# A change to a kernel

A Trainium2 kernel in raw Bass. Each change is traced through the code before it is run; then its result is given, and at the end why.

## The inputs

From the reference program:

~~~python
kernel_name = 'mk_audio_tower_d2_tok_audfeat256_r4_0ecc2e'
~~~

The reference program's inputs, by name, type and shape:

~~~text
x: float32 [8, 4, 750]
L0_tok_conv_w: float32 [9, 4, 4, 3]
L0_tok_conv_b: float32 [9, 4]
L0_tok_bn_gamma: float32 [9, 4]
L0_tok_bn_beta: float32 [9, 4]
L0_tok_bn_mean: float32 [9, 4]
L0_tok_bn_var: float32 [9, 4]
L0_tok_out_w: float32 [64, 4, 1]
L0_tok_out_b: float32 [64]
L0_attn_Q: float32 [8, 32, 64]
L0_attn_K: float32 [8, 32, 64]
L0_attn_VO: float32 [8, 64, 64]
L0_ffn_gate_w: float32 [64, 8]
L0_ffn_gate_b: float32 [8]
L0_ffn_w1: float32 [8, 64, 256]
L0_ffn_b1: float32 [8, 256]
L0_ffn_w2: float32 [8, 256, 64]
L0_ffn_b2: float32 [8, 64]
L1_attn_pos_phases: float32 [4096, 32]
L1_attn_window_deltas: float32 [5]
L1_attn_mc_w: float32 [64, 64]
L1_attn_mc_b: float32 [64]
L1_attn_hop_w1: float32 [96, 64]
L1_attn_hop_b1: float32 [64]
L1_attn_hop_w2: float32 [64, 132]
L1_attn_hop_b2: float32 [132]
L1_attn_cpe_w: float32 [64, 32]
L1_attn_cpe_b: float32 [32]
L1_attn_ve_w: float32 [64, 64]
L1_attn_ve_b: float32 [64]
L1_attn_kce_w: float32 [64, 64]
L1_attn_kce_b: float32 [64]
L1_attn_ksk_w1: float32 [128, 64]
L1_attn_ksk_b1: float32 [64]
L1_attn_ksk_w2: float32 [64, 32]
L1_attn_ksk_b2: float32 [32]
L1_attn_sg_w1: float32 [64, 32]
L1_attn_sg_b1: float32 [32]
L1_attn_sg_w2: float32 [32, 1]
L1_attn_sg_b2: float32 [1]
L1_attn_ln_g: float32 [64]
L1_attn_ln_b: float32 [64]
L1_attn_out_w: float32 [64, 64]
L1_attn_out_b: float32 [64]
L1_ffn_router_w1: float32 [64, 32]
L1_ffn_router_b1: float32 [32]
L1_ffn_router_w2: float32 [32, 6]
L1_ffn_router_b2: float32 [6]
L1_ffn_expert_w1: float32 [6, 64, 64]
L1_ffn_expert_b1: float32 [6, 64]
L1_ffn_expert_w2: float32 [6, 64, 64]
L1_ffn_expert_b2: float32 [6, 64]
L1_ffn_expert_w3: float32 [6, 64, 64]
L1_ffn_expert_b3: float32 [6, 64]
~~~

## The kernel

This version passes the check below. Parts that the changes do not touch are left out, as marked.

~~~python
from contextlib import ExitStack
import concourse.bass as bass
import numpy as np
from concourse import mybir
F32 = mybir.dt.float32
BF16 = mybir.dt.bfloat16
U32 = mybir.dt.uint32
ALU = mybir.AluOpType
ACT = mybir.ActivationFunctionType
AX = mybir.AxisListType.X
B, CIN, L, D = 8, 4, 750, 64
NP, NJ, R = 4, 6, 125
NT, NG = NP * NJ, NP * NJ * 2
HALF = L // 2
NB, KT = 9, 3
NS, SEG = 3, 250
HEADS, QR = 8, 32
# ... lines 18 to 21 left out
PH, PP, WN = 4, 32, 5
E1 = 6
EPS = 1e-5
PI_IN = 3.1415925
# ... lines 26 to 34 left out
def build(nc, t, out):
    with ExitStack() as ctx:
# ... lines 37 to 55 left out
        trig = sb("trig", [R, 2, NJ * PP + WN])
# ... lines 57 to 112 left out
        QA, at = view(0, [2, HEADS, L], BF16)
        QB, at = view(at, [2, HEADS, L], BF16)
        KA, at = view(at, [2, HEADS, L], BF16)
        KB, at = view(at, [2, HEADS, L], BF16)
# ... lines 117 to 153 left out
        TC, at = view(at, [NG, PH, PP], parts=R)
        TK, at = view(at, [NT, 2, 2, PP], parts=R)
        SC, _ = view(0, [NG, PH, PP], parts=R)
        SK, _ = view(6144, [NT, 2, 2, PP], parts=R)
        QF, _ = view(9216, [8, 2 * R])
        QQ = TC.rearrange("r g h p -> r g (h p)")
        FF = SC.rearrange("r g h p -> r g (h p)")
# ... lines 161 to 172 left out
        GA, at = view(at, [6, NG], parts=R)
# ... lines 174 to 176 left out
        HT, _ = view(t_end + L, [2, HALF])
# ... lines 178 to 181 left out
        H1, at = view(at, [4, HALF])
# ... lines 183 to 192 left out
        S = {}
# ... lines 194 to 197 left out
        sem(*[f"{what}{k}" for k in range(4) for what in ("centred", "squared", "variance", "rstd", "normed")])
        sem("dve_chain", "act_chain", "pool_chain")
        sem("zeroed", "dma_conv", "dma_weights", "consts", "w96", "conv_w", "bn_var", "bn_rstd",
            "conv_x", "vo_ready", "xbuf_zero",
# ... lines 202 to 208 stand in the diff
            "cosines", "prod", "vsum", "uv", "qf_ready", "ff", "state", "h_pre", "lnx",
            "route1", "route1_ex", "h4", "stored")
        gathered = [S["gathered0"], S["gathered1"], S["gathered2"], S["gathered3"]]
# ... lines 212 to 223 left out
            return bank[k % 8], free[k % 8]
        def emptied(eng, name):
            k = jobs[name]
# ... lines 227 to 232 stand in the diff
            return ap.unsqueeze(1).to_broadcast([ap.shape[0], n, ap.shape[1]])
        taps = []
        for i in range(NB):
            mm = [(2, 0, 0, SEG, 0)]
            for tap, shift in ((1, 2 ** i), (0, 2 ** (i + 1))):
                q, r = divmod(shift, SEG)
                if q < NS:
                    mm.append((tap, q, r, SEG, 0))
                if q + 1 < NS and r:
                    mm.append((tap, q + 1, 0, r, SEG - r))
# ... lines 243 to 261 stand in the diff
                back.append(("masked", x - 1))
            if 2 <= x < NT + 2:
                back.append(("retrieved", x - 2))
            for p in range(NP):
                k = x - NJ * (p + 1) - 2
                if 0 <= k <= 10 and k not in (3, 9):
                    back.append((("centre", "variance", "normalize", "", "transpose", "product",
                                  "centre", "variance", "normalize", "", "transpose")[k], 2 + k // 6, p))
            if x == 9:
                back.append(("room", 0))
# ... lines 272 to 275 left out
        for b in range(B):
            if b == 1:
                lns += [(1, 3), (1, 3 + NP)]
            if b:
                lns.append((2, b - 1))
        lns.append((2, B - 1))
        ln_at = {x: k for k, x in enumerate(lns)}
        def ring_jobs(n, c):
            found = []
            if n + 2 < NU:
                found += [("score", n + 2, 4 * c + i) for i in range(4)]
            if c == 1 and n + 1 < NU:
                found.append(("shift", n + 1))
            b, hp = divmod(n, 4)
            if hp < 2 and b + 1 < B and c >= 2:
                found.append(("proj", b + 1, hp, (c - 2) // 2, c % 2))
            k = 6 * hp + c - 2
            if b > 0 and 0 <= k < 12:
                found.append(("out", b - 1, k // 2, k % 2))
            if b < 2 and hp == 2 and c < 2:
                found.append(("xt", 1, b + 2, c))
# ... lines 297 to 300 left out
        def side_jobs(n, c):
            b, hp = divmod(n, 4)
            found = []
            if b < 2 and hp < 2 and c in (2, 4):
                found.append(("ln_mean" if c == 2 else "ln_std", 1, b + 2 + NP * hp))
            if b > 0:
                if hp == 2 and c in (3, 4):
                    found.append(("ln_mean" if c == 3 else "ln_std", 2, b - 1))
                if hp == 3 and c in (2, 3):
                    found.append(("choose" if c == 2 else "weigh", b - 1))
            if b > 1:
                if hp == 0 and c == 2:
                    found.append(("slots", b - 2))
# ... lines 314 to 321 stand in the diff
        after += [("out", b, j, h) for j in range(NJ) for h in range(2)]
        after += [("ln_mean", 2, b), ("ln_std", 2, b), ("xt", 2, b, 0), ("xt", 2, b, 1), ("logits", b), ("choose", b),
                  ("weigh", b), ("pos", b), ("slots", b)] + [("scatter", b, j) for j in range(NJ)]
        order = before + [x for n in range(NU) for c in range(6) for x in ring_jobs(n, c) + side_jobs(n, c)] + after
        on_ring = ("proj", "score", "shift", "out", "xt", "logits", "pos")
        ring_at = {x: k for k, x in enumerate(y for y in order if y[0] in on_ring)}
        nproj = {x: k for k, x in enumerate(y for y in order if y[0] == "proj")}
        ring_bank = [bank[0], bank[1]]
        st_bank = [[bank[2], bank[3]], [bank[4], bank[5]]]
# ... lines 331 to 333 left out
        for qk, name in enumerate(("L0_attn_Q", "L0_attn_K")):
            prep.append((qload[:, qk, :, 64:128], t[name].rearrange("(g h) r d -> (h r) g d", g=2)))
        for h2 in range(2):
            rowsl = slice(64 * h2, 64 * h2 + 64)
            vo = t["L0_attn_VO"].rearrange("(hp h) d e -> h d hp e", h=2)[h2]
            prep.append((voload[rowsl, 0, :, :], vo))
            prep.append((voload[rowsl, 1, :, :], t["L0_attn_VO"].rearrange("(hp h) d e -> h d hp e", h=2)[h2, 63]
                       .partition_broadcast(64)))
        for a in range(2):
            r = slice(64 * a, 64 * a + 64)
# ... lines 344 to 380 left out
        def _(pe):
# ... lines 382 to 445 left out
            def ring(job):
# ... lines 447 to 451 left out
                if kind == "proj":
                    _, b, g, qk, th = job
# ... lines 454 to 458 left out
                elif kind == "score":
                    _, n, i = job
                    b, hp = divmod(n, 4)
                    h2, j, half = i // 12, i // 2 % 6, i % 2
# ... lines 463 to 472 left out
                elif kind == "xt":
                    _, k_, b, h = job
                    p = b % NP
                    pe.wait_ge(S["lnb_done"], ln_at[(k_, b + NP if k_ == 1 else b)] + 1)
# ... lines 477 to 487 left out
                elif kind == "pos":
                    b = job[1]
                    pe.wait_ge(S["onehot"], b + 1)
                    pe.wait_ge(S["onehot_sum"], b + 1)
                    pe.matmul(ps[0:R, 0:NJ * E0], triu[0:R, 0:R], OH, start=True, stop=False)
                    last = pe.matmul(ps[0:R, 0:NJ * E0], ones[0:R, 0:R], SO[:, 0:NJ, :], start=False, stop=True)
                else:
                    _, b, j, h = job
                    for i in range(2):
                        hp = 2 * h + i
                        if j == 0 and i == 0:
                            pe.wait_ge(S["ctx_out"], 2 * (4 * b + 2 * h + 2))
# ... lines 500 to 523 stand in the diff
                if th == 0:
                    pe.wait_ge(S["exp_done"], 12 * n + 2 * c + 2)
                    if c == 0:
                        pe.wait_ge(S["v_ready"], p + 1)
                if c == 0 and n:
                    pe.wait_ge(S["ctx_out"], 2 * n - 1 + th)
                for h2 in range(2):
                    last = pe.matmul(ctx_bank[th][64 * h2:64 * h2 + 64, 0:HALF], XN[:, p, c, a, :],
                                     PR[:, (2 * c + h2) % 4, th * HALF:(th + 1) * HALF],
                                     start=(c == 0), stop=(c == 5), tile_position=(0, 64 * h2))
                if th == 1:
                    last.then_inc(S["pv_done"], 1)
            for job in before:
                ring(job)
# ... lines 538 to 557 stand in the diff
            for job in after:
                if job in ring_at:
                    ring(job)
            pe.wait_ge(S["xb_loaded"], 16 * 8)
# ... lines 562 to 568 left out
            def expert_in(e):
                emptied(pe, ("xbt", e, 0))
                emptied(pe, ("xbt", e, 1))
# ... lines 572 to 577 left out
            def expert_out(e):
                for a in range(2):
                    for fh in range(2):
                        for nn in range(2):
                            emptied(pe, ("h1", e, a, fh, nn))
# ... lines 583 to 608 left out
            def hidden(p):
                for h in range(2):
                    emptied(pe, ("xt", 1, p, h))
                for th in range(2):
                    cols = slice(p * L + th * HALF, p * L + (th + 1) * HALF)
                    for name, w in (("hop", W["hop1"]), ("sg", W["sg1"])):
                        ps, done = take(pe, (name, p, th))
                        pe.matmul(ps[0:w.shape[1], 0:HALF], w, XT[:, cols], start=True, stop=True).then_inc(done, 1)
# ... lines 617 to 619 left out
                    pe.matmul(ps[:, 0:HALF], W["ksk1"], XT[:, cols], start=True, stop=False)
                    pe.matmul(ps[:, 0:HALF], W["ksm"], CX[:, cols], start=False, stop=True).then_inc(done, 1)
            def tokens(p):
                for th in range(2):
                    emptied(pe, ("ksk", p, th))
                pe.wait_ge(S["hop_act"], 2 * (p + 1))
                for i in range(NJ * p, NJ * p + NJ):
                    cols = slice(i * R, (i + 1) * R)
                    ps, done = take(pe, ("tok", i))
                    pe.matmul(ps[0:R, 0:320], XT[:, cols], W["wta"], start=True, stop=True)
                    pe.matmul(ps[0:R, 320:384], KG[:, cols], W["ksk2"], start=True, stop=True)
                    pe.matmul(ps[0:R, 384:386], SG[0:64, cols], W["sg2"][0:64, :], start=True, stop=True)\
                        .then_inc(done, 1)
                    ps, done = take(pe, ("ao", i))
                    pe.matmul(ps[0:R, 0:264], HG[:, cols], W["hop2"], start=True, stop=True).then_inc(done, 1)
            for kind, p in front:
                if kind == "transpose":
                    transposes(1, xn_tile, p, S["normed1"])
                elif kind == "hidden":
                    hidden(p)
                elif kind == "tokens":
                    tokens(p)
            pe.wait_ge(S["gate"], 1)
            for name, m in (("gcum", triu), ("gtot", ones)):
                ps, done = take(pe, name)
                pe.matmul(ps[0:R, 0:NG], m[0:R, 0:R], GA[:, 0, :], start=True, stop=True).then_inc(done, 1)
            def features(x):
# ... lines 647 to 652 stand in the diff
                    pe.transpose(ps[:, R:2 * R], FF[:, 2 * x + a, :], ident[0:R, 0:R]).then_inc(done, 1)
            def masked(x):
                p, j = divmod(x, NJ)
                g = 2 * x
                for k in range(2):
                    ps, done = take(pe, ("sm", x, k))
                    for a in range(2):
                        if k == 0:
                            emptied(pe, ("qf", x, a))
# ... lines 662 to 664 left out
                if j < NJ - 1:
                    ps, done = take(pe, ("state", x))
                    for a in range(2):
                        last = pe.matmul(ps[:, a * 128:(a + 1) * 128], FF[:, g + a, :],
                                         CV[:, g // 2, a].rearrange("r c d -> r (c d)"), start=True, stop=True)
                    last.then_inc(done, 1)
            def retrieved(x):
                p, j = divmod(x, NJ)
                g = 2 * x
                emptied(pe, ("sm", x, 0))
                emptied(pe, ("sm", x, 1))
# ... lines 676 to 710 left out
            for p in range(NP):
                emptied(pe, ("xt", 3, p, 0))
                emptied(pe, ("xt", 3, p, 1))
                for th in range(2):
                    cols = slice(p * L + th * HALF, p * L + (th + 1) * HALF)
                    ps, done = take(pe, ("rh", p, th))
                    pe.matmul(ps[0:64, 0:HALF], W["rw1"], XT[:, cols], start=True, stop=True).then_inc(done, 1)
# ... lines 718 to 731 left out
            def layer2(x):
# ... lines 733 to 735 left out
                pe.matmul(ps[:, 0:HALF], e2w[:, ep, :], H1[:, x % 4, :], start=True, stop=True).then_inc(done, 1)
# ... lines 737 to 758 left out
        def _(sp):
# ... lines 760 to 778 left out
            for job in order:
                if job[0] == "proj" and job[4] == 1:
                    _, b, g, qk, th = job
                    dma = S["qk_dma0"] if g == 0 else S["qk_dma1"]
                    sp.wait_ge(S["split3"], nproj[job] + 1)
                    if b >= 2:
                        sp.wait_ge(S["st_done"], 48 * (b - 1))
                    for arr, terms in (((QA, (0, 0, 1)), (QB, (0, 2, 1))), ((KA, (0, 1, 0)), (KB, (2, 0, 1))))[qk]:
                        for s, term in enumerate(terms):
                            sp.dma_start(arr[32 * s:32 * s + 32, b % 2, 4 * g:4 * g + 4, :],
                                         SP[:, qk, term, :]).then_inc(dma, 16)
                if job[0] == "shift":
# ... lines 791 to 793 left out
                    for term in range(3):
                        dst = QB[96 + term:97 + term, b % 2, 2 * hp:2 * hp + 2, :]
                        sp.dma_start(dst.rearrange("o h (j r) -> o (h j) r", r=R), MT[12 * term:12 * term + 12, n % 2, 0:R])\
                            .then_inc(S["shift_dma"], 16)
# ... lines 798 to 831 left out
        def _(pool):
# ... lines 833 to 877 left out
            def rstd(k, p):
                pool.wait_ge(S[f"variance{k}"], p + 1)
                pool.tensor_tensor(lnst[:, 3, p, :], lnst[:, 2, p, :], mhalf[0:R, 0:2 * NJ], ALU.pow)\
                    .then_inc(S[f"rstd{k}"], 1)
# ... lines 882 to 884 left out
            for a in range(2):
                pool.memset(KB[96:99, a], 1.0).then_inc(S["kb_ones"], 1)
                pool.wait_ge(S["kb_ones"], a + 1)
# ... lines 888 to 894 left out
            for job in order:
                kind = job[0]
                if kind == "proj":
                    _, b, g, qk, th = job
                    q = nproj[job]
                    cols = slice(th * HALF, (th + 1) * HALF)
# ... lines 901 to 904 left out
                elif kind == "score" and job[2] == 23:
                    n = job[1]
                    pool.wait_ge(S["mx_neg"], n + 1)
                    if n >= 2:
                        pool.wait_ge(S["ring_full"], ring_at[("shift", n - 2)] + 1)
# ... lines 910 to 918 left out
                elif kind == "ln_mean":
                    k, b = ln_at[job[1:3]], job[2]
                    p, a = b % NP, b // NP
                    pool.wait_ge(S["lnb_sum"], k + 1)
# ... lines 923 to 925 left out
                    pool.tensor_tensor(XSQ, x, x, ALU.mult).then_inc(S["lnb_x"], 1)
                elif kind == "ln_std":
                    k, b = ln_at[job[1:3]], job[2]
                    p, a = b % NP, b // NP
                    pool.wait_ge(S["lnb_ssq"], k + 1)
# ... lines 931 to 933 left out
                    pool.tensor_tensor(x, x, over(lnb[:, 3, :], NJ, D), ALU.mult).then_inc(S["lnb_done"], 1)
                elif kind == "choose":
# ... lines 936 to 942 left out
                    ins.then_inc(S["onehot_sum"], 1)
                elif kind == "slots":
                    b = job[1]
                    tiles = slice(NJ * b, NJ * b + NJ)
                    pool.wait_ge(S["pos_ready"], b + 1)
                    link(pool.tensor_scalar(kept, pos, float(CAP), None, ALU.is_le))
                    link(pool.tensor_tensor(pk[:, tiles], prob[:, tiles], kept, ALU.mult))
# ... lines 950 to 953 left out
                    link(pool.tensor_copy(slot_in[:, tiles], sx))
                    link(pool.tensor_scalar(sy, pos, float(CAP), -1.0, ALU.min, ALU.add))
                    link(pool.tensor_tensor(sy, sy, sl, ALU.add))
                    link(pool.tensor_copy(slot_out[:, tiles], sy))
# ... lines 958 to 967 left out
                if job == after[NJ]:
                    pool.wait_ge(S["st_done"], 12 * NU)
                    pool.memset(w1p, 0.0).then_inc(S["late_zero"], 1)
                    pool.wait_ge(S["late_zero"], 1)
            pool.memset(big[:, 0, :], 1.0e4)
# ... lines 973 to 980 stand in the diff
                            out=YG[:, i, :], out_offset=None, in_=ybuf,
                            in_offset=bass.IndirectOffsetOnAxis(ap=slot_out[:, g:g + 1], axis=0),
                            bounds_check=E0 * ROWS - 1, oob_is_err=False).then_inc(gathered[p], 16)
            def residual(p):
                pool.wait_ge(S["normed1"], p + 1)
                link(pool.tensor_tensor(pairs(H, p), pairs(H, p), pairs(XN, p), ALU.add))
                pool.tensor_tensor(pairs(H, p), pairs(H, p), rows(bias[0:R, OB:OB + D], 2 * NJ), ALU.add)\
                    .then_inc(S["h_pre"], 1)
# ... lines 989 to 1000 stand in the diff
            link(pool.tensor_tensor(GA[:, 5, :], GA[:, 4, :], mhalf[0:R, 0:NG], ALU.pow))
            link(pool.tensor_scalar(GA[:, 5, :], GA[:, 5, :], RS, None, ALU.mult))
            def chunk(q):
                p = q // 3
                g = slice(4 * q, 4 * q + 4)
                tiles = slice(2 * q, 2 * q + 2)
                pool.wait_ge(S["cosines"], 2 * (p + 1))
# ... lines 1008 to 1010 left out
                cc, sc = (x[:, g].rearrange("r g h p -> r (g h) p") for x in (TC, SC))
                wa, wb = (over(WA[:, i, 16 * q:16 * q + 16], 16, PP) for i in range(2))
                p2, p3 = (PT[:, q % 2, i].rearrange("r g h p -> r (g h) p") for i in (2, 3))
                pool.tensor_tensor(p2, sc, wa, ALU.mult)
                link(pool.tensor_tensor(p3, cc, wb, ALU.mult))
                pool.tensor_tensor(p2, p2, p3, ALU.add).then_inc(S["vsum"], 1)
# ... lines 1017 to 1032 stand in the diff
                kind, x = event[0:2]
                if kind == "chunk":
                    chunk(x)
                elif kind == "variance":
                    rstd(x, event[2])
                elif kind == "normalize" and x == 2:
# ... lines 1039 to 1050 left out
        def _(act):
            for i in range(NB):
# ... lines 1053 to 1056 left out
                if i == 4:
                    for qk in range(2):
                        for a in range(2):
                            ps, done = filled(act, ("qkp", qk, a))
                            act.wait_ge(S["zeroed"], 2)
                            act.activation(qkp[:, a, qk, :].rearrange("p (g r h) -> p g h r", g=2, h=4),
                                           ps[:, 0:256].rearrange("p (g h r) -> p g h r", g=2, h=4), ACT.Copy)\
                               .then_inc(done, 1)
                if i == 5:
                    ps, done = filled(act, "kcet")
                    act.activation(W["kcet"][0:64, 0:64], ps[0:64, 0:64], ACT.Copy)
                    act.activation(W["kcet"][0:64, 64:128], ps[0:64, 0:64], ACT.Copy).then_inc(done, 1)
# ... lines 1069 to 1085 left out
            act.activation(trig[:, 1, :], phases, ACT.Sin).then_inc(S["trig_done"], 1)
            act.activation(trig[:, 0, :], trig[:, 0, :], ACT.Sin, bias=halfpi[0:R, :], scale=-1.0)\
               .then_inc(S["trig_done"], 1)
            def squares(k, p, src):
                act.wait_ge(S[f"centred{k}"], p + 1)
                i = p % 2 if k < 2 else k - 2
                if p >= (2 if k < 2 else 1):
                    act.wait_ge(S[f"variance{k}"], p - 1 if k < 2 else p)
# ... lines 1094 to 1105 left out
            def split1(job):
                _, b, g, qk, th = job
# ... lines 1108 to 1113 left out
                act.activation(SP[:, qk, 0, th * HALF:(th + 1) * HALF], ring_bank[k % 2][:, 0:HALF], ACT.Copy,
                               scale=(0.125 if qk == 0 else 1.0)).then_inc(S["split1"], 1)
            def exp_(n, c, h2):
                x = 12 * n + 2 * c + h2
                act.wait_ge(S["st_done"], x + 1)
                if x >= 4:
                    act.wait_ge(S["pv_done"], x // 2 - 1)
                act.activation(PR[:, x % 4, :].rearrange("r (h c) -> r h c", h=2),
                               psum[0:R, 2 + 2 * h2:4 + 2 * h2, 0:HALF], ACT.Exp).then_inc(S["exp_done"], 1)
# ... lines 1123 to 1149 left out
            def copy_out(name, dst):
                ps, done = filled(act, name)
                k = jobs[name]
                act.activation(dst, ps[0:dst.shape[0], 0:dst.shape[1]], ACT.Copy).then_inc(done, 1)
# ... lines 1154 to 1170 left out
            for kind, p in front:
                if kind == "centre":
# ... lines 1173 to 1175 left out
                elif kind == "hidden":
                    for th in range(2):
                        cols = slice(p * L + th * HALF, p * L + (th + 1) * HALF)
                        emptied(act, ("hop", p, th))
                        act.activation(HG[:, cols], HT[:, th, :], ACT.Gelu).then_inc(S["hop_act"], 1)
                        for name, dst, b_, w in (("sg", SG, W["sgb1"], 64), ("ksk", KG, W["kb"], 128)):
# ... lines 1182 to 1209 stand in the diff
                    if x >= 4:
                        k = jobs[("ret", x - 4)]
                        act.wait_ge(full[k % 8], k // 8 + 1)
                    act.activation(QF[:, (2 * x + a) % 8, :], ps[:, 0:2 * R], ACT.Copy).then_inc(done, 1)
# ... lines 1214 to 1223 stand in the diff
                elif kind == "centre":
                    p = event[2]
                    src = xn_flat(p) if x == 3 else CO[:, NJ * p:NJ * p + NJ, :].rearrange("r j d -> r (j d)")
# ... lines 1227 to 1229 left out
            for p in range(NP):
                for th in range(2):
                    name = ("rh", p, th)
                    ps, done = filled(act, name)
                    act.activation(RH[0:64, p * L + th * HALF:p * L + (th + 1) * HALF], ps[0:64, 0:HALF], ACT.Relu,
# ... lines 1235 to 1241 left out
            def hidden_out(layer, x):
                a, p, th, ep = units1[x]
                name = (f"l{layer}", x)
                dst = H1[:, x % 4, :] if layer == 1 else H2[:, ep, p * L + th * HALF:p * L + (th + 1) * HALF]
                b_ = (W["e1b"] if layer == 1 else W["e2b"])[:, ep:ep + 1]
                ps, done = filled(act, name)
                act.activation(dst, ps[:, 0:HALF], ACT.Relu, bias=b_).then_inc(done, 1)
# ... lines 1249 to 1254 left out
        def _(dve):
# ... lines 1256 to 1316 left out
            def centre(k, p, src, dst):
# ... lines 1318 to 1321 left out
            def variance(k, p):
# ... lines 1323 to 1325 left out
                dve.tensor_scalar(lnst[:, 2, p, :], lnst[:, 0, p, :], 1.0 / D, EPS, ALU.mult, ALU.add)\
                   .then_inc(S[f"variance{k}"], 1)
            def normalize(k, p, dst):
                dve.wait_ge(S[f"rstd{k}"], p + 1)
# ... lines 1330 to 1338 left out
            for job in order:
# ... lines 1340 to 1343 left out
                if job[0] == "score":
                    _, n, i = job
                    dve.reduce_max(MX[:, n % 2, i:i + 1], ps[0:R, 0:HALF], AX).then_inc(S["ring_free"], 1)
# ... lines 1347 to 1352 left out
                elif job[0] == "proj":
                    _, b, g, qk, th = job
# ... lines 1355 to 1361 left out
                elif job[0] == "shift":
                    n = job[1]
                    if n >= 2:
                        dve.wait_ge(S["shift_dma"], 48 * (n - 1))
# ... lines 1366 to 1376 left out
                elif job[0] == "choose":
                    link(dve.reduce_max(mx, LG, AX))
                    dve.tensor_tensor(LD, LG, over(mx, NJ, E0), ALU.subtract).then_inc(S["route_ld"], 1)
# ... lines 1380 to 1382 left out
                    dve.tensor_tensor(OH, rows(iota8, NJ), over(im, NJ, E0), ALU.is_equal).then_inc(S["onehot"], 1)
                elif job[0] == "pos":
# ... lines 1385 to 1390 left out
                    dve.reciprocal(prob[:, NJ * b:NJ * b + NJ], sums).then_inc(S["pos_ready"], 1)
                elif job[0] == "ln_mean":
                    b = job[2]
                    if job[1] == 2:
                        dve.wait_ge(S["att_h"], NJ * (b + 1))
                    dve.reduce_sum(lnb[:, 0, :], H[:, b % NP, :, b // NP, :], AX).then_inc(S["lnb_sum"], 1)
                elif job[0] == "ln_std":
                    dve.wait_ge(S["lnb_x"], ln_at[job[1:3]] + 1)
                    dve.reduce_sum(lnb[:, 2, :], XSQ, AX).then_inc(S["lnb_ssq"], 1)
                elif job[0] == "out":
# ... lines 1401 to 1406 left out
                    if h == 1:
                        dve.wait_ge(S["ring_free"], k + 1)
                        link(dve.reduce_sum(OR, OT.rearrange("r h d -> r d h"), AX))
                        dve.tensor_tensor(H[:, p, j, a, :], H[:, p, j, a, :], OR, ALU.add).then_inc(S["att_h"], 1)
            dve.wait_ge(S["att_h"], NJ * B)
# ... lines 1412 to 1429 left out
            def routed(p):
                dve.wait_ge(gathered[p], 16 * 12)
# ... lines 1432 to 1443 left out
            def running_mean(p):
                for h in range(2):
                    emptied(dve, ("xt", 1, p, h))
                cols = slice(p * L, (p + 1) * L)
                link(dve.tensor_tensor_scan(CX[:, cols], ones[:, 0:1].to_broadcast([128, L]), XT[:, cols], 0.0,
                                            ALU.mult, ALU.add))
                dve.tensor_tensor(CX[:, cols], CX[:, cols], pos1, ALU.mult).then_inc(S["cx"], 1)
# ... lines 1451 to 1473 left out
            for kind, p in front:
# ... lines 1475 to 1489 left out
                elif kind == "tokens":
# ... lines 1491 to 1499 left out
            dve.tensor_tensor(WE, over(WS, G4, WN), rows(hdl, G4), ALU.mult).then_inc(S["warg"], 1)
            dve.wait_ge(S["wexp"], 1)
            for i in range(2):
                link(dve.tensor_tensor(WX, WE, rows(trig[:, i, NJ * PP:], G4), ALU.mult))
# ... lines 1504 to 1514 left out
            link(dve.tensor_copy(GA[:, 2, :], ps2[0:R, 0:NG]))
            dve.sem_inc(done2, 1)
            tot, pre = (GA[:, i, :].rearrange("r (p j a) -> r p j a", p=NP, a=2) for i in (2, 3))
            link(dve.memset(GA[:, 3, :], 0.0))
            for j in range(1, NJ):
                link(dve.tensor_tensor(pre[:, :, j, :], pre[:, :, j - 1, :], tot[:, :, j - 1, :], ALU.add))
# ... lines 1521 to 1532 stand in the diff
                dve.wait_ge(S["cosines"], 2 * (p + 1))
                cc, sc = (x[:, g].rearrange("r g h p -> r (g h) p") for x in (TC, SC))
                wa, wb = (over(WA[:, i, 16 * q:16 * q + 16], 16, PP) for i in range(2))
                p0, p1 = (PT[:, q % 2, i].rearrange("r g h p -> r (g h) p") for i in (0, 1))
                dve.tensor_tensor(p0, cc, wa, ALU.mult)
                dve.tensor_tensor(p1, sc, wb, ALU.mult).then_inc(S["prod"], 1)
                dve.wait_ge(S["prod"], q + 1)
                link(dve.tensor_tensor(p0, p0, p1, ALU.subtract))
                dve.reduce_sum(UV[:, 0], PT[:, q % 2, 0].rearrange("r g h p -> r g p h"), AX)
                dve.wait_ge(S["vsum"], q + 1)
# ... lines 1543 to 1547 left out
                cp, sp_ = (trig[:, i, j * PP:(j + 2) * PP].rearrange("r (j p) -> r j p", p=PP).unsqueeze(2)
                           .to_broadcast([R, 2, 2, PP]) for i in (0, 1))
                qc, qs = (QQ[:, g, 32 * i:32 * i + 32].rearrange("r (j a) p -> r j a p", a=2) for i in (0, 1))
# ... lines 1551 to 1556 left out
            mask = triu[0:R, 0:R].unsqueeze(1).to_broadcast([R, 2, R])
            def masked(x):
# ... lines 1559 to 1566 left out
                if j < NJ - 1:
                    ps, done = filled(dve, ("state", x))
                    for c in range(2):
                        r = slice(64 * c, 64 * c + 64)
# ... lines 1571 to 1576 left out
                    dve.wait_ge(S["state"], 2 * (p * (NJ - 1) + j + 1))
                    dve.sem_inc(done, 1)
            for event in back:
# ... lines 1580 to 1585 stand in the diff
                    p = event[2]
                    for h in range(2):
                        ps, done = filled(dve, ("product", p, h))
# ... lines 1589 to 1591 left out
                elif kind in ("centre", "variance", "normalize"):
# ... lines 1593 to 1597 left out
                    if kind == "centre":
                        for i in range(NJ if x == 2 else 0):
                            emptied(dve, ("ret", NJ * p + i))
                        for h in range(2 if x == 3 else 0):
                            emptied(dve, ("product", p, h))
                        centre(x, p, src, dst)
                    elif kind == "variance":
                        variance(x, p)
                    else:
                        normalize(x, p, dst)
# ... lines 1608 to 1614 left out
            dve.tensor_tensor(GE, GL, over(m1, NG, E1), ALU.subtract).then_inc(S["route1"], 1)
# ... lines 1616 to 1678 left out
~~~

## The check

Each version is built for the chip and then run in the instruction-level simulator with its race detector on. The run must end, and the outputs must be finite and agree with the reference within bounds. A version can fail by a data race, a semaphore race, a deadlock, NaN or inf, wrong values, a read of memory that it has not written, or a refusal by the build. The simulator fills memory that was never written with NaN and refuses most reads of bytes that still belong to an earlier tile.

## Change 1, to the kernel above

~~~diff
--- before.py
+++ after.py
@@ -202,7 +202,7 @@
             "ppt", "ppf", "trig_r", "trig_done")
         sem("ring_full", "ring_free", "split1", "resid", "split2", "split3", "qk_dma0", "qk_dma1", "kb_ones", "v_ready",
             "mx_half", "mx_neg", "shift_in", "shift_out", "shift_dma", "st_done", "exp_done", "pv_done", "ctx_out",
-            "att_h", "lnb_sum", "lnb_x", "lnb_ssq", "lnb_done", "onehot_sum", "pos_ready", "big_set", "dma_prep")
+            "att_h", "lnb_sum", "lnb_x", "lnb_ssq", "lnb_done", "onehot_sum", "pos_ready", "memory", "big_set", "dma_prep")
         sem("late_zero", "w_late", "big", "route_ld", "route_ex", "onehot", "slots", "scattered", "xb_loaded",
             "y_stored", "gathered0", "gathered1", "gathered2", "gathered3",
             "pos", "cx", "hop_act", "tanh", "width", "gate", "warg", "wexp", "wab", "gc", "rg", "sines", "absd",
@@ -227,6 +227,9 @@
             eng.wait_ge(free[k % 8], k // 8 + 1)
         def pairs(buf, p):
             return buf[:, p].rearrange("r j a d -> r (j a) d")
+        def phases_of(p, heads, keys):
+            return (heads[:, 12 * p:12 * p + 12].rearrange("r g h p -> r (g h p)"),
+                    keys[:, NJ * p:NJ * p + NJ].rearrange("r j k a p -> r (j k a p)"))
         def over(ap, n, width):
             return ap.unsqueeze(2).to_broadcast([ap.shape[0], n, width])
         def rows(ap, n):
@@ -243,19 +246,27 @@
             taps.append(mm)
         NU = 4 * B
         mx, im, pos, sums, kept, sl, sx, tx, sy = (r1[:, i, :] for i in range(9))
-        front = [("gathered", 0), ("centre", 0), ("gathered", 1), ("centre", 1)]
+        front = [("gathered", 0), ("centre", 0), ("variance", 0), ("gathered", 1), ("centre", 1), ("normalize", 0)]
         for p in range(NP):
-            front += [("variance", p), ("normalize", p), ("transpose", p), ("mean", p), ("hidden", p)]
+            front.append(("transpose", p))
+            if p + 2 < NP:
+                front += [("gathered", p + 2), ("centre", p + 2)]
+            front.append(("mean", p))
+            if p + 1 < NP:
+                front.append(("variance", p + 1))
             if p:
                 front.append(("tokens", p - 1))
-            if p + 2 < NP:
-                front += [("gathered", p + 2), ("centre", p + 2)]
+            if p + 1 < NP:
+                front.append(("normalize", p + 1))
+            front.append(("hidden", p))
         front.append(("tokens", NP - 1))
         NC = NT // 2
-        back = [("chunk", 0), ("chunk", 1)]
+        back = [("chunk", 0), ("cosines", 2), ("chunk", 1)]
         for x in range(NT + 13):
             if x < NT and x % 2 == 0 and x // 2 + 2 < NC:
                 back.append(("chunk", x // 2 + 2))
+            if x == 2:
+                back.append(("cosines", 3))
             if x < NT:
                 back.append(("features", x))
             if 1 <= x <= NT:
@@ -314,8 +325,9 @@
                 if hp < 2 and c >= 3:
                     found.append(("scatter", b - 2, 3 * hp + c - 3))
             return found
-        before = [("proj", 0, g, qk, th) for g in range(2) for qk in range(2) for th in range(2)]
-        before += [("score", n, i) for n in range(1) for i in range(24)] + [("shift", 0)]
+        before = [("proj", 0, 0, qk, th) for qk in range(2) for th in range(2)]
+        before += [("score", 0, i) for i in range(24)] + [("shift", 0)]
+        before += [("proj", 0, 1, qk, th) for qk in range(2) for th in range(2)]
         before += [("score", 1, i) for i in range(24)]
         b = B - 1
         after = [("slots", b - 1)] + [("scatter", b - 1, j) for j in range(NJ)]
@@ -500,24 +512,25 @@
                         last = pe.matmul(ps[0:R, i * 130:(i + 1) * 130], CT[:, b % 2, hp, j * R:(j + 1) * R],
                                          vox[:, hp, :], start=True, stop=True)
                 last.then_inc(S["ring_full"], 1)
-            def scores_t(n, c, h2):
+            def scores_t(n, c, h2, th):
                 b, hp = divmod(n, 4)
                 x = 12 * n + 2 * c + h2
-                if x >= 2:
-                    pe.wait_ge(S["exp_done"], x - 1)
-                if c == 0 and h2 == 0:
-                    pe.wait_ge(S["shift_dma"], 48 * (n + 1))
-                    if n == 0:
-                        pe.wait_ge(S["kb_ones"], 2)
+                if th == 0:
+                    if x >= 2:
+                        pe.wait_ge(S["exp_done"], x - 1)
+                    if c == 0 and h2 == 0:
+                        pe.wait_ge(S["shift_dma"], 48 * (n + 1))
+                        if n == 0:
+                            pe.wait_ge(S["kb_ones"], 2)
                 h = 2 * hp + h2
-                for th in range(2):
-                    cols = slice(th * HALF, (th + 1) * HALF)
-                    ps = st_bank[h2][th][0:R, 0:HALF]
-                    pe.matmul(ps, KA[0:96, b % 2, h, c * R:(c + 1) * R], QA[0:96, b % 2, h, cols],
-                              start=True, stop=False)
-                    last = pe.matmul(ps, KB[0:99, b % 2, h, c * R:(c + 1) * R], QB[0:99, b % 2, h, cols],
-                                     start=False, stop=True)
-                last.then_inc(S["st_done"], 1)
+                cols = slice(th * HALF, (th + 1) * HALF)
+                ps = st_bank[h2][th][0:R, 0:HALF]
+                pe.matmul(ps, KA[0:96, b % 2, h, c * R:(c + 1) * R], QA[0:96, b % 2, h, cols],
+                          start=True, stop=False)
+                last = pe.matmul(ps, KB[0:99, b % 2, h, c * R:(c + 1) * R], QB[0:99, b % 2, h, cols],
+                                 start=False, stop=True)
+                if th == 1:
+                    last.then_inc(S["st_done"], 1)
             def values(n, c, th):
                 b = n // 4
                 p, a = b % NP, b // NP
@@ -538,20 +551,18 @@
             for n in range(NU):
                 for c in range(6):
                     js = ring_jobs(n, c)
-                    scores_t(n, c, 0)
-                    for job in js[0:1]:
-                        ring(job)
-                    scores_t(n, c, 1)
-                    for job in js[1:2]:
-                        ring(job)
+                    rest = [(1, scores_t, (n, c, h2, th)) for h2 in range(2) for th in range(2)]
                     u = 6 * n + c - 1
                     if u >= 0:
-                        values(u // 6, u % 6, 0)
-                    for job in js[2:3]:
-                        ring(job)
-                    if u >= 0:
-                        values(u // 6, u % 6, 1)
-                    for job in js[3:]:
+                        rest += [(2, values, (u // 6, u % 6, th)) for th in range(2)]
+                    total, spent, m = sum(x[0] for x in rest), 0, 0
+                    for share, emit, what in rest:
+                        emit(*what)
+                        spent += share
+                        while m < len(js) and (2 * m + 1) * total < 2 * spent * len(js):
+                            ring(js[m])
+                            m += 1
+                    for job in js[m:]:
                         ring(job)
             values(NU - 1, 5, 0)
             values(NU - 1, 5, 1)
@@ -647,6 +658,7 @@
                 p, j = divmod(x, NJ)
                 pe.wait_ge(S["qf_ready"], x // 2 + 1)
                 pe.wait_ge(S["ff"], x // 2 + 1)
+                pe.wait_ge(S["memory"], x // 2 + 1)
                 for a in range(2):
                     ps, done = take(pe, ("qf", x, a))
                     pe.transpose(ps[:, 0:R], QQ[:, 2 * x + a, :], ident[0:R, 0:R])
@@ -973,8 +985,8 @@
             pool.memset(big[:, 1, :], -1.0e4).then_inc(S["big"], 1)
             pool.memset(YT[:, :, CAP:ROWS], 0.0).then_inc(S["big"], 1)
             pool.wait_ge(S["y_stored"], 16 * 8)
-            def gather(p):
-                for j in range(NJ):
+            def gather(p, js=range(NJ)):
+                for j in js:
                     for a in range(2):
                         g, i = a * NT + p * NJ + j, (p * NJ + j) * 2 + a
                         pool.indirect_dma_start(
@@ -989,12 +1001,14 @@
             gather(0)
             pool.iota(out=pos1, pattern=[[1, L]], base=1, channel_multiplier=0,
                       allow_small_or_imprecise_dtypes=True).then_inc(S["pos"], 1)
-            gather(1)
-            for kind, p in front:
-                if kind == "variance":
-                    rstd(1, p)
-                elif kind == "gathered" and p >= 2:
-                    gather(p)
+            gather(1, range(3))
+            rstd(1, 0)
+            gather(1, range(3, NJ))
+            gather(2)
+            rstd(1, 1)
+            gather(3)
+            rstd(1, 2)
+            rstd(1, 3)
             for p in range(NP):
                 residual(p)
             pool.wait_ge(S["gc"], 1)
@@ -1017,16 +1031,9 @@
                 pool.wait_ge(S["prod"], q + 1)
                 pool.wait_ge(S["vsum"], q + 1)
                 for i, x in ((0, TK), (1, SK)):
-                    kk, ss = (x[:, tiles, w] for w in (0, 1))
-                    fs, fq = (v[:, g, 64 + 32 * i:96 + 32 * i].rearrange("r (j a) p -> r j a p", a=2)
-                              for v in (FF, QQ))
-                    pool.tensor_copy(fs, ss)
-                    pool.tensor_tensor(fq, kk, over(GA[:, 5, g], 4, PP).rearrange("r (j a) p -> r j a p", a=2),
-                                       ALU.mult)
-                    j = 2 * (q % 3)
-                    pool.tensor_copy(FF[:, g, 32 * i:32 * i + 32].rearrange("r (j a) p -> r j a p", a=2),
-                                     trig[:, i, j * PP:(j + 2) * PP].rearrange("r (j p) -> r j p", p=PP).unsqueeze(2)
-                                     .to_broadcast([R, 2, 2, PP]))
+                    fq = QQ[:, g, 64 + 32 * i:96 + 32 * i].rearrange("r (j a) p -> r j a p", a=2)
+                    pool.tensor_tensor(fq, x[:, tiles, 0],
+                                       over(GA[:, 5, g], 4, PP).rearrange("r (j a) p -> r j a p", a=2), ALU.mult)
                 v = CV[:, tiles, :, 1, :].rearrange("r j a d -> r (j a) d")
                 pool.tensor_tensor(v, v, over(GA[:, 0, g], 4, D), ALU.mult).then_inc(S["ff"], 1)
             for event in back:
@@ -1182,28 +1189,41 @@
                             ps, done = filled(act, (name, p, th))
                             act.activation(dst[0:w, cols], ps[0:w, 0:HALF], ACT.Gelu, bias=b_[0:w, :])\
                                .then_inc(done, 1)
-            for p in range(NP):
-                for i in range(NJ * p, NJ * p + NJ):
-                    emptied(act, ("ao", i))
-                for x, dim in ((TC[:, 12 * p:12 * p + 12], "r g h p -> r (g h p)"),
-                               (TK[:, NJ * p:NJ * p + NJ], "r j k a p -> r (j k a p)")):
-                    x = x.rearrange(dim)
-                    act.activation(x, x, ACT.Tanh).then_inc(S["tanh"], 1)
+                elif kind == "tokens":
+                    for i in range(NJ * p, NJ * p + NJ):
+                        emptied(act, ("ao", i))
+                    for x in phases_of(p, TC, TK):
+                        act.activation(x, x, ACT.Tanh).then_inc(S["tanh"], 1)
             act.activation(WS, WS, ACT.Sigmoid).then_inc(S["width"], 1)
             act.activation(GA[:, 0, :], GA[:, 1, :], ACT.Sigmoid).then_inc(S["gate"], 1)
             act.wait_ge(S["warg"], 1)
             act.activation(WE, WE, ACT.Exp).then_inc(S["wexp"], 1)
-            act.wait_ge(S["tanh"], 2 * NP)
-            for p in range(NP):
-                for x, y, dim in ((TC[:, 12 * p:12 * p + 12], SC[:, 12 * p:12 * p + 12], "r g h p -> r (g h p)"),
-                                  (TK[:, NJ * p:NJ * p + NJ], SK[:, NJ * p:NJ * p + NJ], "r j k a p -> r (j k a p)")):
-                    act.activation(y.rearrange(dim), x.rearrange(dim), ACT.Sin, scale=PI_IN).then_inc(S["sines"], 1)
-            for p in range(NP):
+            def sines(p):
+                act.wait_ge(S["tanh"], 2 * (p + 1))
+                for x, y in zip(phases_of(p, TC, TK), phases_of(p, SC, SK)):
+                    act.activation(y, x, ACT.Sin, scale=PI_IN).then_inc(S["sines"], 1)
+            def cosines(p):
                 act.wait_ge(S["absd"], 2 * (p + 1))
-                for x, dim in ((TC[:, 12 * p:12 * p + 12], "r g h p -> r (g h p)"),
-                               (TK[:, NJ * p:NJ * p + NJ], "r j k a p -> r (j k a p)")):
-                    x = x.rearrange(dim)
+                for x in phases_of(p, TC, TK):
                     act.activation(x, x, ACT.Sin, bias=halfpi[0:R, :], scale=-PI).then_inc(S["cosines"], 1)
+            def memory_features(q):
+                g = slice(4 * q, 4 * q + 4)
+                j = 2 * (q % 3)
+                act.wait_ge(S["prod"], q + 1)
+                act.wait_ge(S["vsum"], q + 1)
+                for i, x in ((0, TK), (1, SK)):
+                    act.activation(FF[:, g, 64 + 32 * i:96 + 32 * i].rearrange("r (j a) p -> r j a p", a=2),
+                                   x[:, 2 * q:2 * q + 2, 1], ACT.Copy)
+                    last = act.activation(FF[:, g, 32 * i:32 * i + 32].rearrange("r (j a) p -> r j a p", a=2),
+                                          trig[:, i, j * PP:(j + 2) * PP].rearrange("r (j p) -> r j p", p=PP)
+                                          .unsqueeze(2).to_broadcast([R, 2, 2, PP]), ACT.Copy)
+                last.then_inc(S["memory"], 1)
+            sines(0)
+            sines(1)
+            cosines(0)
+            sines(2)
+            cosines(1)
+            sines(3)
             def feature_tiles(x):
                 for a in range(2):
                     ps, done = filled(act, ("qf", x, a))
@@ -1214,10 +1234,15 @@
             def retrieved_out(x):
                 ps, done = filled(act, ("ret", x))
                 act.wait_ge(S["ff"], x // 2 + 1)
+                act.wait_ge(S["memory"], x // 2 + 1)
                 act.activation(CO[:, x, :], ps[0:R, 0:128], ACT.Copy).then_inc(done, 1)
             for event in back:
                 kind, x = event[0:2]
-                if kind == "features":
+                if kind == "chunk":
+                    memory_features(x)
+                elif kind == "cosines":
+                    cosines(x)
+                elif kind == "features":
                     feature_tiles(x)
                 elif kind == "retrieved":
                     retrieved_out(x)
@@ -1521,12 +1546,12 @@
             link(dve.tensor_tensor(GA[:, 4, :], ps[0:R, 0:NG], GA[:, 3, :], ALU.add))
             dve.sem_inc(done, 1)
             dve.tensor_scalar(GA[:, 4, :], GA[:, 4, :], 1.0, None, ALU.max).then_inc(S["gc"], 1)
-            for p in range(NP):
+            def absolute(p):
                 dve.wait_ge(S["sines"], 2 * (p + 1))
-                for x, dim in ((TC[:, 12 * p:12 * p + 12], "r g h p -> r (g h p)"),
-                               (TK[:, NJ * p:NJ * p + NJ], "r j k a p -> r (j k a p)")):
-                    x = x.rearrange(dim)
+                for x in phases_of(p, TC, TK):
                     dve.scalar_tensor_tensor(x, x, -1.0, x, ALU.mult, ALU.max).then_inc(S["absd"], 1)
+            absolute(0)
+            absolute(1)
             def chunk(q):
                 p = q // 3
                 g = slice(4 * q, 4 * q + 4)
@@ -1580,6 +1605,8 @@
                 kind, x = event[0:2]
                 if kind == "chunk":
                     chunk(x)
+                elif kind == "cosines":
+                    absolute(x)
                 elif kind == "masked":
                     masked(x)
                 elif kind == "product":
~~~

### Trace

1. Hunks in order.
- Semaphore `memory` is added.
- `phases_of` is added. It views 12 groups of TC/SC and 6 tiles of TK/SK as flat [R, 1536] and [R, 768].
- `front` is reordered, and `back` gains `("cosines", 2)` and `("cosines", 3)`.
- `before` puts score 0 and shift 0 ahead of the g=1 projections.
- `scores_t` takes `th`. The PE loop spreads ring jobs over six shares of work.
- PE `features` waits on `memory`.
- Pool `gather` takes a subset, and the `rstd` calls are placed by hand.
- Pool chunk loses the FF writes, and ACT `memory_features` takes them.
- ACT tanh moves into `tokens`. Sines and cosines go per p.
- `retrieved_out` waits on `memory`.
- DVE `absolute` goes per p.

2. Front by hand: gathered0, centre0, variance0, gathered1, centre1, normalize0. p=0: transpose0, gathered2, centre2, mean0, variance1, normalize1, hidden0. p=1: transpose1, gathered3, centre3, mean1, variance2, tokens0, normalize2, hidden1. p=2: transpose2, mean2, variance3, tokens1, normalize3, hidden2. p=3: transpose3, mean3, tokens2, hidden3, and then tokens3. Each (kind, p) occurs once.

3. Can Pool and DVE block each other? Pool runs gather0, half of gather1, rstd0, the rest of gather1, gather2, rstd1, gather3, rstd2, rstd3. `rstd(1, 0)` waits variance 1, and DVE variance0 needs gathered0 alone. `rstd(1, 1)` needs variance1, which stands on DVE behind gathered2; gather(2) is issued before it. variance2 stands behind gathered3, and gather(3) precedes rstd2. The half gathers are `range(3)` and `range(3, NJ)`, so each p still issues 12 DMAs, matching `16 * 12`. No cycle.

4. Squares use two slots, `i = p % 2`. Centre2 waits variance >= 1 and centre3 waits >= 2. DVE variance0 precedes centre2, and variance1 precedes centre3. The slot is read before it is rewritten.

5. PE order is T0 H0 T1 tok0 H1 T2 tok1 H2 T3 tok2 H3 tok3. T1 needs normalize1, ahead of DVE hidden0, which needs nothing from T1. tok0 waits `hop_act` 2 and the ksk evacuations, both from ACT hidden0, ahead of ACT tokens0. ACT tokens0 waits `emptied(act, ("ao", i))` for six tiles. DVE tokens0 precedes DVE hidden1, and PE tok0 precedes H1. Nothing in tok0 needs ACT hidden1. The three lists (PE, ACT, DVE) agree, so bank recycling by `take` follows one order.

6. Tanh for p=0 now runs ahead of ACT hidden1, and so before DVE writes tokens for p=1. The tanh slices are groups 0–11 and tiles 0–5, and each next p is disjoint. The wait on `ao` is the old one, per p. The lines where DVE fills TC and TK are left out; the old tanh had no wait beyond these.

7. `before`: the proj order (g, qk, th) is unchanged, so `nproj` is unchanged. Scores 0 and 1 have hp 0 and 1, heads 0–3, which SP fills through `arr[..., 4 * g:4 * g + 4]` at g=0, counted on `qk_dma0`. Unit 2 needs g=1, and its score jobs come in ring_jobs(0, c), after `before`. SP meets shift 0 before the g=1 copies. Shift 0 depends on score 0 only, so the chain runs. The exact waits in PE's score branch are left out, but the split semaphore names are keyed by g.

8. `scores_t`: th=0 carries every wait, and th=1 follows on the same queue. `st_done` is incremented on th=1's last matmul. The Trainium skill states on its TensorE page that matmuls complete in program order, so st_done covers both banks. `exp_` reads banks 2 + 2*h2 and the next, as before.

9. Ring spread with five jobs and total 8: the test is 8(2m+1) < 10·spent. spent 1 emits job 0; spent 3 emits job 1; at spent 4, 40 < 40 fails; spent 6 emits jobs 2 and 3; spent 8 emits job 4. Order is kept. At n=0, c=0 the total is 4 with four jobs: job m goes after share m+1, since 4(2m+1) < 8(m+1) always holds. Any leftovers go out in `js[m:]`, and an empty js emits none. Could an earlier job need later values? `out` for b-1, half 1 first appears at hp 0, c=3 and needs units to 4b-1; the last values of 4b-1 are emitted at c=0 of n=4b. Closed. A ring job now sits between th=0 and th=1, so an ACT split placed after that step's exp would matter only for a job two places earlier, in the previous step. The ACT loop is left out.

10. ACT/DVE phases: sines0, sines1, cosines0 (absd 2), sines2, cosines1 (absd 4), sines3. DVE absolute0 and absolute1 need sines 2 and 4. Then DVE chunk0 (cosines 2), absolute2 (sines 6), chunk1. ACT has memory0 (prod 1, vsum 1), cosines2 (absd 6), memory1. At x=2: DVE chunk3, absolute3; ACT memory3, cosines3 (absd 8). Chunk 3 needs cosines 4, chunk 6 at x=8 needs 6, and chunk 9 at x=14 needs 8. No cycle appears. PE, Pool and the rest test `kind` by name where printed.

11. FF aliases SC and QQ aliases TC. Does ACT overwrite SC[g] while it is read? DVE's last reader, p1, increments `prod`. Pool's p2 reads SC before the op that increments `vsum`. memory_features waits both at q+1. Pool's write of QQ columns 64:128 keeps both waits, and DVE's 0:64 follows its `vsum` wait. Closed.

12. ACT reading its own results: is trig, SK or TK visible without a direct wait? SK: DVE absolute(p) waits `sines` 2(p+1) before any chunk of that p increments `prod`. TK: chunk waits `cosines` 2(p+1) before `prod`. trig: DVE reads `trig[:, i, NJ*PP:]` for WX long before chunk 0, behind its wait on `wexp`, so its ordering after ACT's trig activations precedes `prod`. All three reach ACT through `prod`.

13. Shapes: FF[:, g, 32 columns] becomes [R, 2, 2, 32]; `x[:, 2q:2q+2, 1]` is [R, 2, 2, 32]; the trig broadcast is the same. All are partition plus three dimensions, fp32 in SBUF, a legal ACT copy. Columns 0:128 of each g are filled: 0:32 and 32:64 from trig, 64:96 and 96:128 from TK and SK.

14. Does the single `memory` increment cover four copies? ACT is strict FIFO per the Trainium skill's PSUM page, and the increment is on the last. PE features waits x//2+1: x=0 waits 1, x=23 waits 12, and 12 chunks supply 12. `masked` reads FF after features(x) on PE. The CO write in `retrieved_out` waits both `ff` and `memory`, covering the readers of TK/SK on Pool and ACT.

15. Weighing: no printed line yields a cycle, an unordered access or an unwritten byte. The riskiest new access is ACT writing FF over SC, closed by `act.wait_ge(S["prod"], q + 1)` and `act.wait_ge(S["vsum"], q + 1)`. What remains is the unseen ACT attention loop and the score waits, where a deadlock would be the likeliest failure. The forecast is a pass.

Verdict before the run: it passes the check (chance of passing: 79 in 100).

### Result

The version passed the check.

## Why change 1 passed

A near version deadlocked:

~~~text
DeadlockException: Deadlock detected!
simulate(): machine quiescent with 17 timeline(s) still parked — deadlock:
  core 0 I-11045: parked on SemWait { wait: SyncWait { sync_type: semaphore, id: 121, ant_name: Some("centred1"), wait_mode: sem_ge_imm, wait_value: Some(2), wait_reg: None }, receive_overhead_ns: 8 }
  core 0 I-14767: parked on SemWait { wait: SyncWait { sync_type: semaphore, id: 194, ant_name: Some("gathered1"), wait_mode: sem_ge_imm, wait_value: Some(192), wait_reg: None }, receive_overhead_ns: 7 }
[cut]
~~~

From that version to this one:

~~~diff
--- before.py
+++ after.py
@@ -247,5 +247,5 @@
         NU = 4 * B
         mx, im, pos, sums, kept, sl, sx, tx, sy = (r1[:, i, :] for i in range(9))
-        front = [("gathered", 0), ("centre", 0), ("gathered", 1), ("variance", 0), ("centre", 1), ("normalize", 0)]
+        front = [("gathered", 0), ("centre", 0), ("variance", 0), ("gathered", 1), ("centre", 1), ("normalize", 0)]
         for p in range(NP):
             front.append(("transpose", p))
~~~

The place most likely to break is Pool's hand-placed sequence: `gather(1, range(3))`, then `rstd(1, 0)`, then `gather(1, range(3, NJ))`. `rstd(1, 0)` waits on `S["variance1"]` >= 1, which DVE raises at `("variance", 0)`. Until that arrives, Pool has issued only 3 x 2 = 6 of the 12 indirect DMAs for p=1, worth 96 of the 192 in `dve.wait_ge(gathered[p], 16 * 12)`.

In this version `front` places `("variance", 0)` ahead of `("gathered", 1)`. DVE therefore raises `variance1` after needing, of the gathers, only `gathered0`, which Pool has issued in full. Pool passes `rstd` and issues the other six.

The near version differs only in that order: DVE met `gathered1` before `variance 0`. I-14767, parked on `gathered1` >= 192, is likely DVE's `routed(1)`. I-11045, parked on `centred1` >= 2, is likely ACT's `squares` for p=1, downstream of it. Pool's wait on `variance1` closes the cycle; its line is not in the printed part of the message.

The deciding rule comes from the code, with the message as witness: an engine's wait holds back the increments that stand behind it. Later pairs keep it too: `gather(2)` precedes `rstd(1, 1)`, and `gather(3)` precedes `rstd(1, 2)`.

On a chip. No chip run of this version is shown, and a pass in the simulator leaves that open.

The trace in hindsight. The forecast was right. Step 3 decided it: "DVE variance0 needs gathered0 alone", with the half gathers summing to 12 DMAs, is the order whose reversal hung the near version. Steps 6, 7, 9 and 14 leaned in part on left-out lines: DVE's filling of TC and TK, PE's score waits, the ACT attention loop and the placement of CO. The pass settles these for the simulator only. The rest of the order count, in steps 2, 5 and 10, also held.

To carry over. When one engine's batch of DMA issues is split around a wait, check that the engine supplying that wait can reach its increment without first waiting for the whole batch.
